# A change to a kernel

A Trainium2 kernel in Tile. Each change is traced through the code before it is run; then its result is given, and at the end why.

## The inputs

From the reference program:

~~~python
kernel_name = 'mk_gnn_resnorm_d1_gnn_r8_220b8f'
_drawn_inputs = setup_inputs
def setup_inputs(seed: int=0):
    np.random.seed(seed)
    _w = jnp.asarray
    def _rec_inputs():
        import jax
        import jax.numpy as jnp
        _gk = jax.random.key(seed)
        x = -0.0005121 + 1.001 * jax.random.normal(jax.random.fold_in(_gk, 1), (6250, 64), jnp.float32)
        _s = jax.random.randint(jax.random.fold_in(_gk, 2), (100000,), 0, 6250, jnp.int32)
        _d = jax.random.randint(jax.random.fold_in(_gk, 3), (100000,), 0, 6250, jnp.int32)
        _loop = jnp.arange(6250, dtype=jnp.int32)
        src = jnp.concatenate([_s, _d, _loop])
        dst = jnp.concatenate([_d, _s, _loop])
        _o = jnp.argsort(dst, stable=True)
        src = src[_o]
        dst = dst[_o]
        edge_attr_64 = -8.16379e-05 + 0.999858 * jax.random.normal(jax.random.fold_in(_gk, 11), (206250, 64), jnp.float32)
        return (x, src, dst, edge_attr_64)
    x, src, dst, edge_attr_64 = _rec_inputs()
    def _L0_gnn_setup():
        import jax, jax.numpy as jnp
        import numpy as np
        N = 6250
        EG = 200000
        IN = 64
        OUT = 64
        H = 4
        D = OUT // H
        key = jax.random.key(seed)
        ks = jax.random.split(key, 12)
        s = 1.0 / np.sqrt(IN)
        return {'x': jax.random.normal(ks[0], (N, IN), jnp.float32), 'edge_attr': jax.random.normal(ks[1], (EG, IN), jnp.float32), 'edge_index': jax.random.randint(ks[2], (2, EG), 0, N, jnp.int32), 'Wq': jax.random.uniform(ks[3], (OUT, IN), jnp.float32, -s, s), 'bq': jax.random.uniform(ks[4], (OUT,), jnp.float32, -s, s), 'Wk': jax.random.uniform(ks[5], (OUT, IN), jnp.float32, -s, s), 'bk': jax.random.uniform(ks[6], (OUT,), jnp.float32, -s, s), 'We': jax.random.uniform(ks[7], (OUT, IN), jnp.float32, -s, s), 'be': jax.random.uniform(ks[8], (OUT,), jnp.float32, -s, s), 'Wv': jax.random.uniform(ks[9], (OUT, IN), jnp.float32, -s, s), 'bv': jax.random.uniform(ks[10], (OUT,), jnp.float32, -s, s)}
    _L0_gnn_all = _L0_gnn_setup()
    _L0_gnn_in = {k: v for k, v in _L0_gnn_all.items() if k in ('Wq', 'bq', 'Wk', 'bk', 'We', 'be', 'Wv', 'bv')}
    del _L0_gnn_all
    return {'x': x, 'src': src, 'dst': dst, 'edge_attr_64': edge_attr_64, 'L0_gnn_Wq': _L0_gnn_in['Wq'], 'L0_gnn_bq': _L0_gnn_in['bq'], 'L0_gnn_Wk': _L0_gnn_in['Wk'], 'L0_gnn_bk': _L0_gnn_in['bk'], 'L0_gnn_We': _L0_gnn_in['We'], 'L0_gnn_be': _L0_gnn_in['be'], 'L0_gnn_Wv': _L0_gnn_in['Wv'], 'L0_gnn_bv': _L0_gnn_in['bv']}
def setup_inputs(seed=0):
    import zlib
    import numpy as np
    out = dict(_drawn_inputs(seed))
    spreads = {}
    factors = {'L0_gnn_bq': 2.919}
    for name, (base, spread) in spreads.items():
        noise = np.random.default_rng([zlib.crc32(name.encode()), seed]).standard_normal(out[name].shape)
        drawn = base * np.exp(spread * noise) if base else spread * noise
        out[name] = jnp.asarray(drawn.astype(out[name].dtype))
    for name, factor in factors.items():
        out[name] = (out[name] * factor).astype(out[name].dtype)
    return out
~~~

## The kernel

This version passes the check below. Parts that the changes do not touch are left out, as marked.

~~~python
from contextlib import ExitStack
import concourse.bass as bass
import concourse.tile as tile
from concourse import mybir
from concourse._compat import with_exitstack
F32 = mybir.dt.float32
BF16 = mybir.dt.bfloat16
I32 = mybir.dt.int32
AF = mybir.ActivationFunctionType
OP = mybir.AluOpType
AX = mybir.AxisListType
P = 128
N = 6250
C = 64
H = 4
D = C // H
E = 206250
T = -(-E // P)
G = 8
NG = -(-T // G)
STEPS = [(g, 2) for g in range(0, NG - 8, 2)] + [(g, 1) for g in range(NG - 8, NG)]
NS = len(STEPS)
NR2 = 112
ONES = NS - 8
WHOLE = NS - 2
LG = 2
RG = 16
NB = 50
NR = P * NB
RING = 8
STEP = 31
SLACK = 27
BATCHES = 16, 32, 47
KEYS = 26 * 8
W = 42
CB = 10
KVB = 5
XG = 4
TB = 4
PAD = N
SPARE = N + 1
TABLES = 4
BIG = N // P
REST = N - BIG * P
def tiles_of(g):
    return min(G, T - g * G)
def tiles_in(s):
    return sum(tiles_of(g) for g in groups_of(s))
def groups_of(s):
    return range(STEPS[s][0], STEPS[s][0] + STEPS[s][1])
BATCH = 4
UNITS = NB // 2
MOST = 4
def first_unit(g):
    return 15 * (g // 2) + 7 * (g % 2)
def when(k):
    return max(g for g in range(2 * k // 15 + 2) if first_unit(g) <= k)
LAST = max(m for m in range(1, NG) if when(UNITS * m - 1) + 6 < NG)
BEGIN = [when(UNITS * m) for m in range(LAST)]
READY = [when(UNITS * m + UNITS - 1) for m in range(LAST)]
PICKED = [(READY[m] + 4, READY[m] + 6) for m in range(LAST)]
ALL_PICKED = {g for pair in PICKED for g in pair}
assert len(ALL_PICKED) == 2 * LAST and min(ALL_PICKED) > 6
assert all(BEGIN[m + 1] > BEGIN[m] + 2 for m in range(LAST - 1))
def place_of(g):
    s = max(s for s in range(NS) if STEPS[s][0] <= g)
    return s, (g - STEPS[s][0]) * G
def is_picked(g, j):
    return g in ALL_PICKED and j >= tiles_of(g) - 2
def about_where(g):
    return STEP * g + g // 32
def layer_norm(nc, pool, acc, p, b):
    mean = pool.tile([P, b], F32, name="mean")[:p]
# ... lines 74 to 76 left out
    sq = pool.tile([P, b, C], F32, name="sq")[:p]
    nc.scalar.activation(sq, acc, AF.Square)
    var = pool.tile([P, b], F32, name="var")[:p]
# ... lines 80 to 85 left out
def tile_gnn(ctx: ExitStack, tc: tile.TileContext, x, xT, wT, bias, beT, weT, eT, src, src_rows, dst,
             dst_rows, out):
    nc = tc.nc
    consts = ctx.enter_context(tc.tile_pool(name="consts", bufs=1))
    dram = ctx.enter_context(tc.tile_pool(name="dram", bufs=1, space=bass.MemoryType.DRAM))
    ctx.enter_context(tc.manual_schedule())
    kv_tab = dram.tile([NR, 2 * C], F32, name="kv_tab")
    q3_tab = dram.tile([NR, 3 * C], BF16, name="q3_tab")
    key_tab = dram.tile([NR2, 2 * G * P], BF16, name="key_tab")
    kv_v = kv_tab.rearrange("(p b) c -> p b c", p=P)
    q3_v = q3_tab.rearrange("(p b) (i c) -> p b i c", p=P, i=3)
    src_i = consts.tile([P, T], I32, name="src_i")
    dst_i = consts.tile([P, T], I32, name="dst_i")
    kvs = [consts.tile([P, 2 * G, 2 * C], F32, name=f"kv{i}") for i in range(KVB)]
    def kv_of(g):
        s = max(s for s in range(NS) if STEPS[s][0] <= g)
        j = (g - STEPS[s][0]) * G
        return kvs[s % KVB][:, j:j + G, :]
    diff = consts.tile([P, P], I32, name="diff")
    nc.gpsimd.iota(diff, pattern=[[1, P]], base=0, channel_multiplier=-1)
    row_i = consts.tile([P, 1], I32, name="row_i")
    nc.gpsimd.iota(row_i, pattern=[[0, 1]], base=0, channel_multiplier=1)
    ident = consts.tile([P, P], F32, name="ident")
    ident_b = consts.tile([P, P], BF16, name="ident_b")
    row = consts.tile([P, 1], F32, name="row")
    row3 = consts.tile([P, 1], F32, name="row3")
    from_row = consts.tile([P, 1], F32, name="from_row")
    upper = consts.tile([P, 1], F32, name="upper")
    half_b = consts.tile([P, 1], BF16, name="half_b")
    row_b = consts.tile([P, 1], BF16, name="row_b")
    minus_row3 = consts.tile([P, 1], F32, name="minus_row3")
    one_p = consts.tile([P, 1], F32, name="one_p")
    ones_b = consts.tile([3, P], BF16, name="ones_b")
    key = consts.tile([P, T, 2], BF16, name="key")
    key_i = consts.tile([P, KEYS], I32, name="key_i")
    base = consts.tile([2, NR2], I32, name="base")
    above = consts.tile([P, 7, 32], F32, name="above")
    below = consts.tile([P, 7, 32], F32, name="below")
    n_wide = consts.tile([1, 1], I32, name="n_wide")
    we_sb = consts.tile([P, 2 * C], F32, name="we_sb")
    be_p = consts.tile([3, G, C], BF16, name="be_p")
    wkv = consts.tile([P, 2, 2 * C], F32, name="wkv")
    w2 = consts.tile([P, 2 * C], F32, name="w2")
    bkv_p = consts.tile([3, BATCH, 2 * C], BF16, name="bkv_p")
    parts = consts.tile([P, NB // 2, 3, 2, C], BF16, name="parts")
    be_col = consts.tile([P, 1], F32, name="be_col")
    acc = consts.tile([P, RING, C], F32, name="acc")
    loads = ctx.enter_context(tc.tile_pool(name="loads", bufs=4))
    windows = ctx.enter_context(tc.tile_pool(name="windows", bufs=8))
    B = BIG + 1
    y = consts.tile([P, B, C], F32, name="y")
    y_flat = y.rearrange("p b c -> p (b c)")
    early = y_flat.bitcast(BF16)
    early_to = [early[:3 * W, k * G * P:(k + 1) * G * P].rearrange("p (j e) -> p j e", j=G) for k in range(4)]
    early_from = early[:, 4 * G * P:4 * G * P + BATCH * P]
    early_odd = y_flat[:, 2 * G * P + BATCH * P // 2:][:, :BATCH * P].bitcast(I32)
    ET, QW, at = {}, {}, {}
    SRC, FROM, ODD, KB, TO = ({} for _ in range(5))
    def fetch_edges(q):
        lo, hi = q * LG * G // 2, min((q + 1) * LG * G, T) // 2
        et = loads.tile([P, LG * G // 2, P], F32, name="et")
        nc.sync.dma_start(et[:, :hi - lo, :], eT[:, lo:hi, :])
        for g in range(q * LG, min((q + 1) * LG, NG)):
            ET[g] = et[:, (g % LG) * G // 2:(g % LG + 1) * G // 2, :]
    def fetch_queries(g):
        if g % RG == 0:
            for i in range(2):
                _, vs = nc.values_load_multi_w_load_instructions(
                    base[i:i + 1, g // 2:(g + RG) // 2], engines=[mybir.EngineType.SP], min_val=0,
                    max_val=N, skip_runtime_bounds_check_because="the least of some destinations")
                for k, v in enumerate(vs):
                    at[g + 2 * k + i] = v
        QW[g] = windows.tile([3 * W, C], BF16, name="qw")
        nc.sync.dma_start(QW[g], q3_tab[bass.ds(at[g], W), :].rearrange("n (i c) -> (n i) c", i=3))
    def fetch_sources(m, pool):
        if m < LAST:
            SRC[m] = pool.tile([P, BATCH * P], I32, name="srcs")
            nc.sync.dma_start(SRC[m], src_rows[m:m + 1, :].to_broadcast([P, BATCH * P]))
    def sources(m, from_, odd):
        if m < LAST:
            FROM[m], ODD[m] = from_, odd
            nc.scalar.activation(FROM[m], SRC[m], AF.Identity, bias=from_row, scale=0.5)
            nc.vector.tensor_scalar(ODD[m], SRC.pop(m), 1, None, op0=OP.bitwise_and)
    def fetch_keys(g, pool):
        n = tiles_of(g) * P
        KB[g] = pool.tile([3 * W, G * P], BF16, name="kb", bufs=4)
        nc.sync.dma_start(KB[g][:, :n], key_tab[g // 2:g // 2 + 1, g % 2 * G * P:][:, :n]
                          .to_broadcast([3 * W, n]))
    def onehot_rows(g, to):
        n = tiles_of(g)
        TO[g] = to
        nc.scalar.activation(TO[g][:, :n, :],
                             KB.pop(g)[:, :n * P].rearrange("p (j e) -> p j e", j=n),
                             AF.Square, bias=minus_row3[:3 * W])
    def onehot_rows_rest(g):
        n = tiles_of(g)
        nc.scalar.activation(TO[g][:, :n, :], TO[g][:, :n, :], AF.Relu, bias=one_p[:3 * W],
                             scale=-1.0)
    def keys(t0):
        n = min(KEYS, T - t0)
        nc.vector.tensor_scalar(key_i[:, :n], dst_i[:, t0:t0 + n], P - 1, None, op0=OP.bitwise_and)
        nc.vector.tensor_copy(key[:, t0:t0 + n], key_i[:, :n, None].to_broadcast([P, n, 2]))
    def gather_kv(g, j):
        t = g * G + j
        return nc.gpsimd.indirect_dma_start(
            out=kv_of(g)[:, j, :], out_offset=None, in_=kv_tab[:, :],
            in_offset=bass.IndirectOffsetOnAxis(ap=src_i[:, t:t + 1], axis=0))
    def lots(s):
        some = []
        for g in groups_of(s):
            js = [j for j in range(tiles_of(g)) if not is_picked(g, j)]
            some += [(g, js[:len(js) // 2]), (g, js[len(js) // 2:])]
        return some
    def behind(ins, other):
        tc.add_manual_dep(ins.ins, other.ins.name, mybir.DependencyInfo(
            mybir.DependencyClass.Sync, mybir.DependencyReason.DATA), reason="lots")
    def gather(lot):
        (g, js), after = lot
        for j in js:
            ins = gather_kv(g, j)
            if j == js[0]:
                behind(ins, after)
    with tc.tile_pool(name="nodes", bufs=1) as nodes, \
            tc.tile_pool(name="chunks", bufs=2) as chunks, \
            tc.tile_pool(name="npsum", bufs=4, space=bass.MemoryType.PSUM) as npsum:
        about_i = nodes.tile([NG // 2, 2], I32, name="about_i")
        nc.gpsimd.iota(about_i, pattern=[[STEP, 2]], base=0, channel_multiplier=2 * STEP)
        from_i = nodes.tile([P, 7, 32], I32, name="from_i")
        nc.gpsimd.iota(from_i, pattern=[[32 * STEP + 1, 7], [STEP, 32]], base=P - SLACK,
                       channel_multiplier=0)
        over_i = nodes.tile([P, 6], I32, name="over_i")
        nc.gpsimd.iota(over_i, pattern=[[-16, 6]], base=-16, channel_multiplier=1)
        three_i = nodes.tile([P, W], I32, name="three_i")
        nc.gpsimd.iota(three_i, pattern=[[-3, W]], base=-3, channel_multiplier=1)
        slots = [kv.rearrange("p t c -> p (t c)") for kv in kvs]
        x_nodes = slots[1][:, :30 * C], slots[3][:, :20 * C]
        by_rows = x.rearrange("(p b) c -> p (b c)", b=NB)
        src_x = nodes.tile([P, XG * G], I32, name="src_x")
        nc.scalar.dma_start(src_x, src[:, :XG * G])
        w_sb = nodes.tile([C + 1, 3 * C], F32, name="w_sb")
# ... lines 226 to 228 left out
        tab = tables.enter_context(tc.tile_pool(name="tables", bufs=1))
        xT_sb = tab.tile([C + 1, NR], F32, name="xT_sb")
        rows_i = tab.tile([NR2, 2, G * P], I32, name="rows_i")
        key_rows = tab.tile([NR2, 2, G * P], BF16, name="key_rows")
# ... lines 233 to 242 left out
        bkv_all = nodes.tile([P, 2 * C], F32, name="bkv_all")
        nc.sync.dma_start(bkv_all, bias[:, :2 * C].to_broadcast([P, 2 * C]))
        bkv_sb = nodes.tile([3, 2 * C], F32, name="bkv_sb")
        nc.sync.dma_start(bkv_sb, bias[:, :2 * C].to_broadcast([3, 2 * C]))
        be_sb = nodes.tile([3, C], F32, name="be_sb")
# ... lines 248 to 253 left out
        XS = [x_rows[:, g * G:(g + 1) * G, :] for g in range(XG)]
        first_tiles = [(g, j) for g in range(XG) for j in range(G)]
        mark = []
        def collect(g, j):
            ins = nc.gpsimd.indirect_dma_start(
                out=XS[g][:, j, :], out_offset=None, in_=x[:, :],
                in_offset=bass.IndirectOffsetOnAxis(ap=src_x[:, g * G + j:g * G + j + 1], axis=0))
            if mark:
                behind(ins, mark[-1])
        for _ in range(G):
            collect(*first_tiles.pop(0))
        about = nodes.tile([NG // 2, 2], F32, name="about")
        over = nodes.tile([P, 6], F32, name="over")
        more32 = nodes.tile([P, 1], F32, name="more32")
        three = nodes.tile([P, W], F32, name="three")
        def numbers():
            nc.vector.tensor_scalar(ident, diff, 0.0, None, op0=OP.is_equal)
            nc.vector.tensor_copy(ident_b, ident)
            nc.vector.tensor_copy(row, row_i)
        def expected():
            nc.vector.tensor_copy(about, about_i)
            nc.vector.tensor_scalar(over, over_i, -0.5, None, op0=OP.is_gt)
            nc.vector.tensor_reduce(more32, over, axis=AX.X, op=OP.add)
            nc.vector.tensor_scalar(about, about, more32[:NG // 2], None, op0=OP.add)
        def thirds_of():
            nc.vector.tensor_scalar(three, three_i, -0.5, None, op0=OP.is_gt)
            nc.vector.tensor_reduce(row3, three, axis=AX.X, op=OP.add)
            nc.vector.tensor_scalar(row3, row3, 3.0, None, op0=OP.mult)
            nc.vector.tensor_scalar(minus_row3, row3, -1.0, None, op0=OP.mult)
        def constants():
            nc.vector.tensor_scalar(from_row, row, -float(NB // 2), P + 0.75, op0=OP.mult, op1=OP.add)
            nc.vector.tensor_scalar(upper, row, C - 0.5, None, op0=OP.is_gt)
            nc.vector.tensor_copy(row_b, row_i)
            nc.vector.tensor_scalar(row_i, row_i, 1, None, op0=OP.arith_shift_right)
            nc.vector.tensor_scalar(half_b, row_i, P + 1.0, None, op0=OP.add)
            nc.vector.memset(one_p, 1.0)
            nc.vector.memset(ones_b, 1.0)
        def three_parts(out_, values, n, times):
            part = nodes.tile([3, n], BF16, name="part", bufs=2)
            mask = nodes.tile([3, 1], F32, name="mask", bufs=2)
            cut = nodes.tile([3, n], F32, name="cut", bufs=2)
            nc.vector.memset(cut, 0.0)
            for i in range(3):
                nc.vector.tensor_copy(part, values)
                nc.vector.tensor_scalar(mask, row[:3], float(i), None, op0=OP.is_equal)
                nc.vector.scalar_tensor_tensor(cut, part, mask, cut, op0=OP.mult, op1=OP.add)
                if i < 2:
                    nc.vector.tensor_sub(values, values, part)
            nc.vector.tensor_copy(out_, cut[:, None, :].to_broadcast([3, times, n]))
        def weights():
            nc.vector.tensor_scalar(wkv[:, :, :C], wkv[:, :, :C], 1.0 / D ** 0.5, None, op0=OP.mult)
            nc.vector.tensor_scalar(bkv_all[:, :C], bkv_all[:, :C], 1.0 / D ** 0.5, None, op0=OP.mult)
            nc.vector.tensor_add(w2, wkv[:, 0], wkv[:, 1])
            nc.vector.tensor_scalar(bkv_sb[:, :C], bkv_sb[:, :C], 1.0 / D ** 0.5, None, op0=OP.mult)
        most = nodes.tile([NR2, 2], F32, name="most")
        least = nodes.tile([NR2, 2], F32, name="least")
        def destinations():
            turned = npsum.tile([2, NR2], F32, name="ps")
# ... lines 312 to 315 left out
            off = nodes.tile([NG // 2, 2], F32, name="off")
# ... lines 317 to 321 left out
            wide = nodes.tile([NR2, 1], F32, name="wide")
            nc.vector.tensor_reduce(wide, most, axis=AX.X, op=OP.add)
            one = nodes.tile([NR2, 1], F32, name="one")
            nc.vector.memset(one, 1.0)
            for i in range(2):
                nc.vector.tensor_scalar(key_rows[:, i], rows_i[:, i], least[:, i:i + 1], 3.0,
                                        op0=OP.subtract, op1=OP.mult)
            return wide, one
        def masks():
            nc.vector.tensor_scalar(from_i, from_i, P - 1, None, op0=OP.bitwise_and)
            from_f = nodes.tile([P, 7, 32], F32, name="from_f")
            nc.vector.tensor_copy(from_f, from_i)
            nc.vector.tensor_scalar(above, from_f, row, None, op0=OP.is_le)
            nc.vector.tensor_scalar(below, from_f, row, None, op0=OP.is_gt)
        q3 = nodes.tile([P, NB, 3, C], BF16, name="q3")
        late = []
        def rest_of_q():
            q, two = late.pop(0)
            nc.scalar.activation(q3[:, two, 1], q, AF.Copy)
            nc.vector.tensor_sub(q3[:, two, 2], q, q3[:, two, 1])
        for i in range(NB // CB):
            bs = slice(i * CB, (i + 1) * CB)
            kv_sb = chunks.tile([P, CB, 2 * C], F32, name="kv_sb")
            for b in range(0, CB, 2):
                two = slice(i * CB + b, i * CB + b + 2)
                ps = npsum.tile([P, 2, 3 * C], F32, name="ps")
                for u in range(2):
                    c0 = (i * CB + b + u) * P
                    mark.append(nc.tensor.matmul(ps[:, u, :], xT_sb[:, c0:c0 + P], w_sb, start=True,
                                                 stop=True))
                nc.scalar.activation(kv_sb[:, b:b + 2, :], ps[:, :, :2 * C], AF.Copy)
                q = ps[:, :, 2 * C:]
                nc.scalar.activation(q3[:, two, 0], q, AF.Copy)
                nc.vector.tensor_sub(q, q, q3[:, two, 0])
                late.append((q, two))
                if len(late) > 1:
                    rest_of_q()
                place = i, b
                if b == 2 and i + 1 < NB // CB:
                    nc.vector.memset(xT_sb[C:C + 1, (i + 1) * CB * P:(i + 2) * CB * P], 1.0)
                if place == (0, 6):
# ... lines 363 to 383 left out
                if place == (3, 4):
                    three_parts(bkv_p, bkv_sb, 2 * C, BATCH)
                if place == (3, 8):
                    wide, one = destinations()
# ... lines 388 to 390 left out
                if first_tiles:
                    collect(*first_tiles.pop(0))
            nc.sync.dma_start(kv_v[:, bs, :], kv_sb)
            if i == 0:
# ... lines 395 to 405 left out
        pw = npsum.tile([1, 1], F32, name="ps")
# ... lines 407 to 410 left out
        late_pool = later.enter_context(tc.tile_pool(name="later", bufs=1))
# ... lines 412 to 418 left out
        def x_turned(g, h):
            tp = npsum.tile([P, 2, P], F32, name="tp", bufs=2)
            for u in range(2):
                j = 4 * h + 2 * u
                nc.tensor.transpose(tp[:, u, :], XS[g][:, j:j + 2, :].rearrange("p j c -> p (j c)"),
                                    ident)
            xe = nodes.tile([P, 2, P], F32, name="xe", bufs=2)
            nc.scalar.activation(xe, tp, AF.Copy)
            return xe
        def first_kv(g, h, xe):
            pv = npsum.tile([P, 4, 2 * C], F32, name="pv", bufs=2)
            for u in range(2):
                nc.tensor.matmul(pv[:, 2 * u:2 * u + 2, :], xe[:, u, :], wkv, start=True, stop=True)
            return nc.vector.tensor_add(kv_of(g)[:, 4 * h:4 * h + 4, :], pv,
                                        bkv_all[:, None, :].to_broadcast([P, 4, 2 * C]))
        def parts_of_x(i, part):
            us = slice(i * 5, (i + 1) * 5)
            xu = x_nodes[i // 3].rearrange("p (u t c) -> p u t c", t=2, c=C)[:, i % 3 * 5:][:, :5]
            if part == 2:
                nc.vector.tensor_sub(parts[:, us, 2], xu, parts[:, us, 1])
            else:
                nc.scalar.activation(parts[:, us, part], xu, AF.Copy)
                if part == 0:
                    nc.vector.tensor_sub(xu, xu, parts[:, us, 0])
        order = [(g, h) for g in range(XG) for h in range(2)]
        xe = x_turned(*order[0])
        for k in range(3):
            parts_of_x(k, 0)
        for i, gh in enumerate(order):
            following = x_turned(*order[i + 1]) if i + 1 < len(order) else None
            added = first_kv(*gh, xe)
            xe = following
            if i:
                gather(((lots(2) + lots(3))[i - 1], added))
            if i < 3:
                parts_of_x(i, 1)
                parts_of_x(i, 2)
            if i in (3, 4):
                parts_of_x(i, 0)
                parts_of_x(i, 1)
                parts_of_x(i, 2)
            if i == 3:
                sources(0, early_from, early_odd)
                keys(0)
            if i % 2:
                onehot_rows(i // 2, early_to[i // 2])
                onehot_rows_rest(i // 2)
        gather(((lots(2) + lots(3))[-1], added))
        for b in range(RING):
            nc.sync.dma_start(acc[:, b, :], x[b * P:(b + 1) * P, :])
        later.close()
    def edge_values(pe, et, n):
        nc.tensor.matmul(pe[:, :n, :], ones_b, be_p[:, :n, :], start=True, stop=False,
                         skip_group_check=True)
        for u in range(n // 2):
            nc.tensor.matmul(pe[:, 2 * u:2 * u + 2, :], et[:, u, :], we_sb, start=False,
                             stop=u == n // 2 - 1, skip_group_check=True)
    rv = nc.values_load(n_wide[0:1, 0:1], min_val=0, max_val=NR2 * 4)
    with tc.If(rv == 0) as branch:
        with tc.tile_pool(name="work", bufs=2) as work, \
                tc.tile_pool(name="accp", bufs=1) as accp, \
                tc.tile_pool(name="fixed", bufs=1, space=bass.MemoryType.PSUM) as fixed, \
                tc.tile_pool(name="psum", bufs=1, space=bass.MemoryType.PSUM) as psum:
            OH, OF, EB, TERM, MSG, SCORE, HOT = ({} for _ in range(7))
            still = fixed.tile([P, 4 * P], F32, name="still")
            col = still[:, :C].bitcast(BF16)
            block2 = still[:, C:C + NB].bitcast(BF16).rearrange("p (b c) -> p b c", c=2)
            nc.tensor.transpose(col, row_b[:, 0:1].to_broadcast([P, P]), ident_b)
            nc.tensor.transpose(still[:, C:C + NB].bitcast(BF16), half_b[:2 * NB].to_broadcast([2 * NB, P]),
                                ident_b[:2 * NB, :2 * NB])
            room = fixed.tile([P, 4 * P], F32, name="room")
            pa = room[:, :3 * C]
            sum_ = room[:, 3 * C:4 * C]
            px = [fixed.tile([P, 4 * P], F32, name=f"pick{k}") for k in range(2)]
            xs = [accp.tile([P, 4 * P], F32, name=f"x{k}") for k in range(2)]
            ee = fixed.tile([P, G // 2, P], F32, name="ee")
            qq = fixed.tile([P, G // 2, P], F32, name="qq")
            qe = [fixed.tile([P, G, C], F32, name=f"qe{k}") for k in range(2)]
            def rooms_of(m):
                return px[m % 2].rearrange("p (j c) -> p j c", j=BATCH)
            def pairs(ap):
                return ap.rearrange("p (a b) -> p a b", b=2)
            def from_odd():
                return (work.tile([P, BATCH * P], BF16, name="from"),
                        work.tile([P, BATCH * P], I32, name="odd"))
            def pieces(g):
                some, k, end = [], max(first_unit(g), 0), min(first_unit(g + 1), UNITS * LAST)
                while k < end:
                    some.append((k, min(end, k + MOST, (k // UNITS + 1) * UNITS)))
                    k = some[-1][1]
                return some
            def hots(k, end):
                m, lo, hi = k // UNITS, k % UNITS, (end - 1) % UNITS + 1
                HOT[k] = work.tile([P, MOST, BATCH * P], BF16, name="hot", bufs=6)
                shape = [P, hi - lo, BATCH * P // 2, 2]
                nc.vector.tensor_tensor(
                    HOT[k][:, :hi - lo].rearrange("p b (a c) -> p b a c", c=2),
                    pairs(FROM[m])[:, None].to_broadcast(shape),
                    block2[:, lo:hi, None, :].to_broadcast(shape), op=OP.is_equal)
            def picks(todo):
                for k, end in todo:
                    hot = HOT.pop(k)
                    for w in range(k, end):
                        m, u = w // UNITS, w % UNITS
                        for part in range(3):
                            product(px[m % 2], parts[:, u, part].rearrange("p t c -> p (t c)"),
                                             hot[:, w - k, :], start=u == 0 and part == 0,
                                             stop=u == UNITS - 1 and part == 2)
            def picked(m):
                nc.vector.scalar_tensor_tensor(xs[m % 2], ODD.pop(m), upper, px[m % 2], op0=OP.is_equal,
                                               op1=OP.mult)
            def picked_kv(m):
                rooms = rooms_of(m)
                product(rooms, ones_b, bkv_p, start=True, stop=False, skip_group_check=True)
                for j in range(BATCH):
                    product(rooms[:, j], xs[m % 2][:, j * P:(j + 1) * P], w2,
                                     start=False, stop=j == BATCH - 1, skip_group_check=True)
            def place_kv(m):
                for i, g in enumerate(PICKED[m]):
                    n = tiles_of(g)
                    nc.scalar.activation(kv_of(g)[:, n - 2:n, :], rooms_of(m)[:, 2 * i:2 * i + 2], AF.Copy)
            mark = []
            def product(*aps, **kw):
                mark.append(nc.tensor.matmul(*aps, **kw))
            def edges(g):
                n = tiles_of(g) // 2
                product(ee[:, :n, :], we_sb, ET[g][:, :n, :], start=True, stop=True)
            def biased(g):
                n = tiles_of(g) // 2
                EB[g] = work.tile([P, G // 2, P], F32, name="eb")
                nc.scalar.activation(EB[g][:, :n], ee[:, :n], AF.Identity, bias=be_col)
            def queries(g):
                n = tiles_of(g)
                for u in range(2):
                    product(qq[u * C:(u + 1) * C, :n // 2, :], QW[g], TO[g][:, u:n:2, :],
                                     start=True, stop=True)
            def terms(g):
                n = tiles_of(g) // 2
                TERM[g] = work.tile([P, G // 2, P], F32, name="term")
                nc.vector.tensor_mul(TERM[g][:, :n], EB.pop(g)[:, :n], qq[:, :n])
            def turn(g):
                for u in range(tiles_of(g) // 2):
                    nc.tensor.transpose(qe[g % 2][:, 2 * u:2 * u + 2, :].rearrange("p j c -> p (j c)"),
                                        TERM[g][:, u, :], ident)
            def onehot_edges(s):
                n, t0 = tiles_in(s), STEPS[s][0] * G
                if s <= ONES or (s - ONES) % 2 == 0:
                    OH[s] = work.tile([P, 2 * G, P], BF16, name="of")
                else:
                    OH[s] = OH[s - 1][:, G:]
                shape = [P, n, P // 2, 2]
                nc.vector.tensor_tensor(OH[s].rearrange("p t (a c) -> p t a c", c=2)[:, :n],
                                        pairs(col)[:, None].to_broadcast(shape),
                                        key[:, t0:t0 + n, None, :].to_broadcast(shape),
                                        op=OP.is_equal)
            def products(g):
                n = tiles_of(g)
                prod = work.tile([P, G, C], F32, name="prod", bufs=1)
                nc.vector.tensor_mul(prod[:, :n, :], kv_of(g)[:, :n, :C], qe[g % 2][:, :n, :])
                SCORE[g] = work.tile([P, G, H], F32, name="score", bufs=3)
                score = SCORE[g][:, :n]
                nc.vector.tensor_reduce(score, prod[:, :n, :].rearrange("p g (h d) -> p g h d", h=H),
                                        axis=AX.X, op=OP.add)
                nc.vector.tensor_scalar(score, score, -5.0, 5.0, op0=OP.max, op1=OP.min)
            def weigh(g):
                score = SCORE[g][:, :tiles_of(g)]
                nc.scalar.activation(score, score, AF.Exp)
            def message(g):
                s, k = place_of(g)
                n = tiles_of(g)
                if s < WHOLE:
                    if k == 0:
                        MSG[s] = work.tile([P, 2 * G, 3, C], BF16, name="msg")
                    to = qe[g % 2][:, :n, :]
                else:
                    MSG[s] = kvs[(s - 2) % KVB][:, G:, :C]
                    to = MSG[s][:, :n, :]
# ... lines 596 to 598 left out
            def part_of(g, i):
                s, k = place_of(g)
                n = tiles_of(g)
                return qe[g % 2][:, :n, :], MSG[s][:, k:k + n, i, :]
            def keep(g, i):
                left, part = part_of(g, i)
                nc.scalar.activation(part, left, AF.Copy)
            def take(g, i):
                left, part = part_of(g, i)
                nc.vector.tensor_sub(left if i == 0 else part_of(g, 2)[1], left, part)
            def widen(s):
                n = tiles_in(s)
                OF[s] = kvs[s % KVB][:, G:, :]
                nc.scalar.activation(OF[s][:, :n, :], OH[s][:, :n, :], AF.Copy)
            def pa_of(s):
                return {NS - 3: px[0][:, :3 * C], NS - 2: px[1][:, :C], NS - 1: pa[:, :C]}.get(s, pa)
            def sums(s):
                n = tiles_in(s)
                for j in range(n):
                    product(pa_of(s), (OF if s >= WHOLE else OH)[s][:, j, :],
                            MSG[s][:, j].rearrange("p i c -> p (i c)") if s < WHOLE else MSG[s][:, j, :],
                            start=j == 0, stop=j == n - 1,
                                     skip_group_check=True)
            def mask_of(mask, s):
                g = STEPS[s][0]
                return mask[:, g // 32, g % 32:g % 32 + 1]
            def first_row(s):
                return about_where(STEPS[s][0]) - SLACK
            def add(s):
                b = first_row(s) // P
                what = pa_of(s)
                if s < WHOLE:
                    nc.vector.tensor_reduce(sum_, what.rearrange("p (i c) -> p c i", i=3), axis=AX.X,
                                            op=OP.add)
                    what = sum_
                for k, mask in ((b, above), (b + 1, below)):
                    if 0 <= k < BIG + 1:
                        slot = acc[:, k % RING]
                        nc.vector.scalar_tensor_tensor(slot, what, mask_of(mask, s), slot,
                                                       op0=OP.mult, op1=OP.add)
            stats = accp.tile([P, B, 2], F32, name="stats")
            rstd = accp.tile([P, B], F32, name="rstd")
            due = {b: min([s for s in range(NS) if first_row(s) >= (b + 1) * P] + [NS])
                   for b in range(B)}
            assert due[B - 3] <= NS - 4 and due[B - 2] < NS and first_row(NS - 1) // P == B - 1
            assert BATCHES[-1] == B - 2
            def close(b):
                slot = acc[:, b % RING]
                nc.vector.tensor_copy(y[:, b, :], slot)
                if b + RING < B:
                    n = P if b + RING < BIG else REST
                    nc.sync.dma_start(slot[:n], x[(b + RING) * P:(b + RING) * P + n, :])
            def spreads(b):
                six = work.tile([P, 6], F32, name="six")
                nc.vector.bn_stats(six, y[:, b, :])
                nc.vector.bn_aggr(stats[:, b, :], six)
            def roots(lo, hi):
                nc.vector.tensor_scalar(rstd[:, lo:hi], stats[:, lo:hi, 1], 1e-5, None, op0=OP.add)
                nc.scalar.activation(rstd[:, lo:hi], rstd[:, lo:hi], AF.Sqrt)
            def scales(lo, hi):
                nc.vector.reciprocal(rstd[:, lo:hi], rstd[:, lo:hi])
            def norm(b):
                nc.vector.tensor_scalar(y[:, b, :], y[:, b, :], stats[:, b, 0:1], rstd[:, b:b + 1],
                                        op0=OP.subtract, op1=OP.mult)
                n = P if b < BIG else REST
                nc.sync.dma_start(out[b * P:b * P + n, :], y[:n, b, :])
            def last_add(s):
                nc.vector.scalar_tensor_tensor(y[:, B - 1, :], pa_of(s), mask_of(above, s), y[:, B - 1, :],
                                               op0=OP.mult, op1=OP.add)
            closed, scaled, normed = 0, 0, 0
            step_of = {g: s for s in range(NS) for g in groups_of(s)}
            ends = {groups_of(s)[-1]: s for s in range(NS)}
            fetch_sources(1, work)
            for g in range(4, 6):
                fetch_keys(g, work)
            fetch_edges(2)
            for g in range(2):
                edges(g)
                biased(g)
                queries(g)
                terms(g)
            turn(0)
            edges(2)
            biased(2)
            for mc in pieces(0):
                hots(*mc)
            for g in range(NG + 1):
                now, before = g < NG, g > 0
                todo, ahead = pieces(g), pieces(g + 1)
                going, where = [], []
                if g < 2:
                    going = lots(4)[2 * g:2 * g + 2]
                elif now and step_of[g] + KVB - 1 < NS:
                    going = lots(step_of[g] + KVB - 1)
                    going = going[:2] if g == groups_of(step_of[g])[0] else going[2:]
                if g % LG == 0 and g + 3 * LG < NG:
                    fetch_edges(g // LG + 3)
                if g + 1 in BEGIN[1:]:
                    fetch_sources(BEGIN.index(g + 1) + 1, work)
                if g + 4 < NG:
                    fetch_queries(g + 4)
                if g + 6 < NG:
                    fetch_keys(g + 6, work)
                done = [s for s in range(NS) if groups_of(s)[-1] + 2 == g]
                parted = now and step_of[g] < WHOLE
                if now:
                    products(g)
                    weigh(g)
                for mc in ahead[:1]:
                    hots(*mc)
                if now:
                    message(g)
                if g + 4 < NG:
                    onehot_rows(g + 4, work.tile([3 * W, G, P], BF16, name="to", bufs=4))
                if parted:
                    keep(g, 0)
                for mc in ahead[1:]:
                    hots(*mc)
                if parted:
                    take(g, 0)
                if g > groups_of(ONES - 1)[-1]:
                    for s in done:
                        add(s)
                if g - 1 in READY:
                    picked(READY.index(g - 1))
                where.append(mark[-1])
                if g + 3 < NG:
                    edges(g + 3)
                if g - 2 in READY:
                    picked_kv(READY.index(g - 2))
                picks(todo[:1])
                where.append(mark[-1])
                picks(todo[1:])
                if g + 1 < NG:
                    turn(g + 1)
                if g + 2 < NG:
                    queries(g + 2)
                if g - 1 in ends and now:
                    sums(ends[g - 1])
                if g + 4 < NG:
                    onehot_rows_rest(g + 4)
                if parted:
                    keep(g, 1)
                if g + 3 < NG:
                    biased(g + 3)
                if g - 1 in BEGIN:
                    sources(BEGIN.index(g - 1) + 1, *from_odd())
                if g - 2 in READY:
                    place_kv(READY.index(g - 2))
                assert len(going) <= len(where)
                for lot in zip(going, where):
                    gather(lot)
                for h in ([g] if g < NG - 3 else []) + ([g + 1] if NG - 4 <= g < NG - 1 else []):
                    if h not in ends:
                        continue
                    s = ends[h]
                    t0 = STEPS[s][0] * G
                    for t in range(t0, t0 + tiles_in(s)):
                        if t and t % KEYS == 0:
                            keys(t)
                    onehot_edges(s)
                    if s >= WHOLE:
                        widen(s)
                if parted:
                    take(g, 1)
                if g <= groups_of(ONES - 1)[-1]:
                    for s in done:
                        add(s)
                if g + 2 < NG:
                    terms(g + 2)
                if done:
                    while closed < B - 2 and due[closed] <= done[-1] + 1:
                        close(closed)
                        spreads(closed)
                        closed += 1
                    if closed in BATCHES and closed > scaled:
                        roots(scaled, closed)
                        scales(scaled, closed)
                        scaled = closed
                    for _ in range(3):
                        if normed < scaled:
                            norm(normed)
                            normed += 1
            sums(NS - 1)
            close(B - 2)
            spreads(B - 2)
            assert normed == B - 2
            roots(B - 2, B - 1)
            close(B - 1)
            last_add(NS - 1)
            spreads(B - 1)
            roots(B - 1, B)
            scales(B - 2, B - 1)
            norm(B - 2)
            scales(B - 1, B)
            norm(B - 1)
    with branch.Else():
        sums = [dram.tile([NR, C], F32, name=f"sums{i}") for i in range(TABLES)]
        with tc.tile_pool(name="gconsts", bufs=1) as gc, \
                tc.tile_pool(name="gloads", bufs=3) as loads, \
                tc.tile_pool(name="ggath", bufs=3) as gath, \
                tc.tile_pool(name="gwork", bufs=1) as work, \
                tc.tile_pool(name="gpsum", bufs=2, space=bass.MemoryType.PSUM) as psum:
            zeros = gc.tile([P, CB * C], F32, name="zeros")
            nc.vector.memset(zeros, 0.0)
            for s in sums:
                for i in range(0, NB, CB):
                    nc.scalar.dma_start(s.rearrange("(p n) c -> p (n c)", p=P)[:, i * C:(i + CB) * C],
                                        zeros)
            q_tab = dram.tile([NR, C], F32, name="q_tab")
            q_sb = gc.tile([P, NB, C], F32, name="q_sb")
            parts = gc.tile([P, NB, 3, C], BF16, name="parts")
            nc.sync.dma_start(parts, q3_v)
            nc.vector.tensor_add(q_sb, parts[:, :, 1], parts[:, :, 2])
            nc.vector.tensor_add(q_sb, q_sb, parts[:, :, 0])
            nc.sync.dma_start(q_tab.rearrange("(p b) c -> p b c", p=P), q_sb)
            upto = gc.tile([P, P], F32, name="upto")
            nc.vector.tensor_scalar(upto, diff, 0.0, None, op0=OP.is_le)
            spare = gc.tile([P, 1], F32, name="spare")
            nc.vector.tensor_scalar(spare, row, float(SPARE), None, op0=OP.add)
            dst_f = gc.tile([P, T], F32, name="dst_f")
            nc.vector.tensor_copy(dst_f, dst_i)
            dst_s = gc.tile([P, T], F32, name="dst_s")
            nc.vector.tensor_scalar(dst_s, dst_f, spare, None, op0=OP.subtract)
            ET, Q, AGG, IDX = {}, {}, {}, {}
            def load(g):
                n = tiles_of(g) // 2
                ET[g] = loads.tile([P, G // 2, P], F32, name="get")
                nc.sync.dma_start(ET[g][:, :n, :], eT[:, g * G // 2:g * G // 2 + n, :])
            def gather(g, j):
                if j == 0:
                    Q[g] = gath.tile([P, G, C], F32, name="gq")
                t = g * G + j
                if g >= 2 * 4 or is_picked(g, j):
                    gather_kv(g, j)
                nc.gpsimd.indirect_dma_start(
                    out=Q[g][:, j, :], out_offset=None, in_=q_tab[:, :],
                    in_offset=bass.IndirectOffsetOnAxis(ap=dst_i[:, t:t + 1], axis=0))
            def scatter(g, j):
                nc.gpsimd.indirect_dma_start(
                    out=sums[(g * G + j) % TABLES][:, :],
                    out_offset=bass.IndirectOffsetOnAxis(ap=IDX[g][:, j:j + 1], axis=0),
                    in_=AGG[g][:, j, :], in_offset=None, compute_op=OP.add)
            def compute(g):
                n = tiles_of(g)
                t0 = g * G
                same = work.tile([P, G, P], F32, name="same")
                count = work.tile([P, G], F32, name="count")
                for b in range(n // 4):
                    pb = psum.tile([P, 4, P], F32, name="gpb")
# ... lines 849 to 856 left out
                rows = work.tile([P, G], F32, name="rows")
                nc.vector.scalar_tensor_tensor(rows[:, :n], count[:, :n], 1.0, dst_s[:, t0:t0 + n],
                                               op0=OP.is_equal, op1=OP.mult)
                IDX[g] = work.tile([P, G], I32, name="idx", bufs=3)
                nc.vector.tensor_scalar(IDX[g][:, :n], rows[:, :n], spare, None, op0=OP.add)
                pe = psum.tile([P, G, C], F32, name="gpe")
                edge_values(pe, ET[g], n)
                prod = work.tile([P, G, C], F32, name="gprod")
                nc.vector.tensor_mul(prod[:, :n, :], kv_of(g)[:, :n, :C], Q[g][:, :n, :])
                nc.vector.tensor_mul(prod[:, :n, :], prod[:, :n, :], pe[:, :n, :])
                score = work.tile([P, G, H], F32, name="gscore")
# ... lines 868 to 873 left out
                AGG[g] = work.tile([P, G, C], F32, name="agg", bufs=2)
                msg = work.tile([P, G, C], F32, name="gmsg")
# ... lines 876 to 878 left out
                pa = psum.tile([P, G, C], F32, name="gpa")
# ... lines 880 to 886 left out
            for g in range(NG + 1):
# ... lines 888 to 891 left out
                for j in range(G):
                    if g + 2 < NG and j < tiles_of(g + 2):
                        gather(g + 2, j)
                    if g and j < tiles_of(g - 1):
                        scatter(g - 1, j)
        with tc.tile_pool(name="last", bufs=1) as last:
            B = BIG + 1
            def both(move, side, ap):
                move(side[:, :BIG, :], ap[:P * BIG, :].rearrange("(p n) c -> p n c", p=P))
                move(side[:REST, BIG, :], ap[P * BIG:N, :])
            acc = last.tile([P, B, C], F32, name="gacc")
            nc.vector.memset(acc[:, BIG, :], 0.0)
            both(nc.sync.dma_start, acc, x)
            for i, s in enumerate(sums):
                part = last.tile([P, B, C], F32, name="part", bufs=2)
                nc.vector.memset(part[:, BIG, :], 0.0)
                both((nc.sync, nc.scalar)[i % 2].dma_start, part, s)
                nc.vector.tensor_add(acc, acc, part)
            layer_norm(nc, last, acc, P, B)
            nc.sync.dma_start(out[:P * BIG, :].rearrange("(p n) c -> p n c", p=P), acc[:, :BIG, :])
            nc.sync.dma_start(out[P * BIG:N, :], acc[:REST, BIG, :])
def kernel(x, src, dst, edge_attr_64, L0_gnn_Wq, L0_gnn_bq, L0_gnn_Wk, L0_gnn_bk,
# ... lines 914 to 917 left out
    def padded(a, n, value=0):
        a = np.asarray(a)
        return np.concatenate([a, np.full((n - a.shape[0], *a.shape[1:]), value, a.dtype)])
    def whole(a):
        return np.ascontiguousarray(np.asarray(a))
    x = whole(x)
    edges = padded(edge_attr_64, P * T).reshape(T // 2, 2, P, C)
    arrays = {
# ... lines 926 to 933 left out
        "in_src_rows": padded(src, P * T).reshape(T, P)[
            [g * G + tiles_of(g) - 2 + j for pair in PICKED for g in pair for j in range(2)]]
            .reshape(LAST, BATCH * P),
        "in_dst": whole(padded(dst, P * T, PAD).reshape(T, P).T),
        "in_dst_rows": padded(dst, NR2 * 2 * G * P, PAD).reshape(NR2, 2, G * P),
    }
    nc = bacc.Bacc("TRN2", target_bir_lowering=False, num_devices=1)
    args = [nc.dram_tensor(n, a.shape, mybir.dt.from_np(a.dtype), kind="ExternalInput").ap()
            for n, a in arrays.items()]
    args.append(nc.dram_tensor("out", (N, C), F32, kind="ExternalOutput").ap())
    with tile.TileContext(nc) as tc:
        tile_gnn(tc, *args)
    return run_bass_kernel_spmd(nc, [arrays], core_ids=[0]).results[0]["out"]
~~~

## The check

Each version is built for the chip and then run in the instruction-level simulator with its race detector on. The run must end, and the outputs must be finite and agree with the reference within bounds. A version can fail by a data race, a semaphore race, a deadlock, NaN or inf, wrong values, a read of memory that it has not written, or a refusal by the build. The simulator fills memory that was never written with NaN and refuses most reads of bytes that still belong to an earlier tile. Tile gives a tile its slot at its first write; tiles of one tag take their slots in the order in which the code first writes them, while other ready work may be reordered; a deadlock over slots is found when the kernel is built. The race detector takes semaphore waits and drains, with what follows from them, as order. Queue order serves between TensorE's matmuls and transposes, except in the row-tile case below; on another engine it does not order a compute instruction's write after an earlier compute instruction's read, whatever the distance. It also counts as data races, when nothing orders them, two engines on one PSUM bank and 32-partition quadrant, reads included; two matmuls from different row tiles of one tiling mode into one bank and quadrant; and two Pool instructions in which different Q7 cores both read or both write the same 16 partitions, the cores being counted from each operand's start partition. A wait on an engine's compute instruction covers its earlier compute instructions. Most reads of SBUF or PSUM bytes last written under another tensor's name are refused, padding included.

## Change 1, to the kernel above

~~~diff
--- before.py
+++ after.py
@@ -500,7 +500,7 @@
                 return ap.rearrange("p (a b) -> p a b", b=2)
             def from_odd():
                 return (work.tile([P, BATCH * P], BF16, name="from"),
-                        work.tile([P, BATCH * P], I32, name="odd"))
+                        work.tile([P, BATCH * P], I32, name="odd", bufs=3))
             def pieces(g):
                 some, k, end = [], max(first_unit(g), 0), min(first_unit(g + 1), UNITS * LAST)
                 while k < end:
@@ -515,15 +515,18 @@
                     HOT[k][:, :hi - lo].rearrange("p b (a c) -> p b a c", c=2),
                     pairs(FROM[m])[:, None].to_broadcast(shape),
                     block2[:, lo:hi, None, :].to_broadcast(shape), op=OP.is_equal)
+            def first_of(todo):
+                return [(k, w, w + 1 == end) for k, end in todo for w in range(k, end)][:2]
+            def rest_of(todo):
+                return [(k, w, w + 1 == end) for k, end in todo for w in range(k, end)][2:]
             def picks(todo):
-                for k, end in todo:
-                    hot = HOT.pop(k)
-                    for w in range(k, end):
-                        m, u = w // UNITS, w % UNITS
-                        for part in range(3):
-                            product(px[m % 2], parts[:, u, part].rearrange("p t c -> p (t c)"),
-                                             hot[:, w - k, :], start=u == 0 and part == 0,
-                                             stop=u == UNITS - 1 and part == 2)
+                for k, w, last in todo:
+                    hot = HOT.pop(k) if last else HOT[k]
+                    m, u = w // UNITS, w % UNITS
+                    for part in range(3):
+                        product(px[m % 2], parts[:, u, part].rearrange("p t c -> p (t c)"),
+                                         hot[:, w - k, :], start=u == 0 and part == 0,
+                                         stop=u == UNITS - 1 and part == 2)
             def picked(m):
                 nc.vector.scalar_tensor_tensor(xs[m % 2], ODD.pop(m), upper, px[m % 2], op0=OP.is_equal,
                                                op1=OP.mult)
@@ -719,22 +722,22 @@
                 if g > groups_of(ONES - 1)[-1]:
                     for s in done:
                         add(s)
-                if g - 1 in READY:
-                    picked(READY.index(g - 1))
+                if g - 2 in READY:
+                    picked(READY.index(g - 2))
                 where.append(mark[-1])
                 if g + 3 < NG:
                     edges(g + 3)
-                if g - 2 in READY:
-                    picked_kv(READY.index(g - 2))
-                picks(todo[:1])
-                where.append(mark[-1])
-                picks(todo[1:])
+                picks(first_of(todo))
+                if g - 1 in ends and now:
+                    sums(ends[g - 1])
                 if g + 1 < NG:
                     turn(g + 1)
                 if g + 2 < NG:
                     queries(g + 2)
-                if g - 1 in ends and now:
-                    sums(ends[g - 1])
+                where.append(mark[-1])
+                if g - 2 in READY:
+                    picked_kv(READY.index(g - 2))
+                picks(rest_of(todo))
                 if g + 4 < NG:
                     onehot_rows_rest(g + 4)
                 if parted:
~~~

### Trace

1. The diff, in order.
   - `from_odd`: tag "odd" of pool `work` goes from 2 slots to `bufs=3`, one more 2048-byte slot per partition.
   - `first_of`, `rest_of`, `picks`: the unit of work becomes one window `(k, w, last)`. This touches `HOT`, tag "hot" and banks `px[0]`, `px[1]`.
   - `picked(m)` moves from `g - 1 in READY` to `g - 2 in READY`. This touches `ODD`, `xs` and `px`.
   - TensorE order in a trip becomes `edges`, two windows, `sums`, `turn`, `queries`, second `where` mark, `picked_kv`, other windows.

2. Sizes. `T` is 1612, `NG` is 202, and the last group has 4 tiles. `first_unit` gives 0, 7, 15, 22, 30, 37, 45, 52, 60, so groups hold 7 and 8 units alternately and a batch has 25.
   - Batch 0: units 0-24, `BEGIN` 0, `READY` 3.
   - Batch 1: units 25-49, `BEGIN` 3, `READY` 6.
   - Batch 2: units 50-74, `BEGIN` 6, `READY` 9.
   - Batch 3: `BEGIN` 10.

3. Space: does the extra slot fit? Bytes per partition, with small tiles padded to 32:
   - consts: `src_i`, `dst_i`, `key` 19344; `kvs` 40960; `parts` 19200; `y` 12544; `acc` 2048; `diff`, `ident`, `ident_b` 1280; `ones_b` 256; `key_i` 832; `base` 448; `above`, `below` 1792; `we_sb`, `w2` 1024; `be_p`, `wkv`, `bkv_p` 3072; eleven small tiles 352. Total 103152.
   - loads 16384 and windows 1024, giving 120560.
   - work: srcs 4096, kb 8192, from 2048, odd 6144, hot 24576, eb 4096, term 4096, of 8192, prod 2048, score 384, msg 12288, to 8192, six 64. Total 84416.
   - accp: `xs` 4096, `stats` 416, `rstd` 224. Total 4736.

   The sum is 209712. The Trainium skill's SBUF page gives about 208 KiB usable, 212992 bytes, after the DMA scratch. About 3280 bytes remain on the printed tiles. `message` is partly left out, and no tile is assumed there. The slot fits.

4. Slots of "odd": can `sources` wait for a `picked` that comes later on VectorE? `sources(m)` is issued at `BEGIN[m-1] + 1`: batch 1 at trip 1, batch 2 at trip 4, batch 3 at trip 7, batch 4 at trip 11. `picked(1)` now runs at trip 8. With two slots, batch 3 at trip 7 would need batch 1's slot before trip 8, which would be a deadlock. With three slots, batch 4 takes batch 1's slot at trip 11, after the read at 8.
   In general batch m+3 is written at `BEGIN[m+2] + 1`. Unit 25m+50 is 26 units after unit 25m+24. The next two groups hold only 15 units and the remainder of the first at most 7, so `BEGIN[m+2] >= READY[m] + 3`. The write is therefore at `READY[m] + 4` or later and the last read at `READY[m] + 2`. `bufs=3` closes it. "from" keeps two slots, but its readers, the `hots` calls, have not moved.

5. Batch 0 uses `early_odd`, which lies inside `y`, and `picked(0)` moves from trip 4 to trip 5. Does `close` overwrite it first? Its float offset is 2048 + 256 = 2304, and 512 words follow: blocks 36 to 43 of `y`. `close(b)` needs `due[b]`, a step whose first row is at or past (b+1)*128. Near 31 rows per group, block 36 closes around group 150. Trip 5 is far earlier.

6. `px` between the last pick and the later `picked`. `picked(m)` reads `px[m % 2]` at `READY[m] + 2`, before `picked_kv(m)` overwrites that bank with `start=True` in the same trip. Do the windows now ahead of `picked_kv` touch the same bank? At that trip they would have to be units of batch m+2, which start at `READY[m] + 3` or later by step 4. For m=0, trip 5 runs units 37-44, all batch 1, bank `px[1]`, while `picked_kv(0)` uses `px[0]`. `place_kv(0)` reads `px[0]` in trip 5 and batch 2 begins there in trip 6.
   A boundary trip such as trip 3 has units 22-24 and 25-29: two windows of batch 0 early, one more late, then batch 1 in the other bank. Each bank's group still opens with `start` at u=0 and its bits are not cleared by the other bank's `first_mm`.

7. `xs`: `picked(m)` writes `xs[m % 2]`, and `picked_kv(m)` reads it later in the same trip. The next writer is `picked(m+2)`, some six trips on. The producer is earlier in program order, so Tile can put its wait on the matmul. `ODD.pop(m)` happens once per m, and the last `READY` is at most 195, so trip `READY + 2` still occurs.

8. The split of `picks`. Trip 0: `pieces(0)` is (0,4), (4,7). `first_of` gives w=0,1 with `last` false; `rest_of` gives 2, 3 (last), 4, 5, 6 (last). `HOT[0]` is looked up three times and popped at w=3. Trip 3: (22,25), (25,29), (29,30); w=22,23 come early, then 24 pops, and so on. A one-window piece is popped on its only use. `hot[:, w - k, :]` keeps its index. The two lists partition every window in order.
   Can "hot" run out? At most three pieces of this trip plus three of the next are live, and six slots exist. The reads of trip g's pieces all precede `hots` of trip g+2, so no slot wait points forward.

9. `sums` ahead of `turn` and `queries`. For step 0, `sums` runs at trip 2. `MSG` parts come from `keep` and `take` of trips 0 and 1, and `OH[0]` was made before. No producer lies later in trip 2. In the two-group part `add(s)` is at trip 3, where no `sums` occurs, so `room` is not overwritten. In the one-group part `add` still precedes `sums`. The late `sums` in `px[0]` and `px[1]` run at trips 200 and 201, after the last `picked_kv`, at trip 197 or earlier. For whole steps `OF` and `MSG` were written by the preceding trip's `widen` and `message`.

10. `turn` and `queries` keep their order against each other. `qe[(g+1) % 2]` was last read by trip g-1, and `qq` by `terms(g+1)` in trip g-1. The Tile dependencies follow these accesses, wherever between the matmuls they sit. The full-height picks and the K=126 queries occupy different banks; the K=3 bias product is still only inside `picked_kv`, followed by full-height products as before, at row tile 0.

11. `where`: still two marks, so `assert len(going) <= len(where)` holds. At trip 0 the second is `queries(2)`, issued before the gathers. The mark depends on QW, TO and earlier vector work, none of which waits on this trip's gathers. `behind` adds an edge from an earlier instruction only, so no cycle closes. The `kvs` writes have their own tracked dependencies through `kv_of`.

12. Weighing. The riskiest new access is the later read of `ODD` and `px` in `picked`. The slot side closes by `bufs=3`, the bank side by the 26-unit distance that keeps `BEGIN[m+2]` beyond `READY[m] + 2`. Space is tight by about 3 KiB but fits on the printed tiles. No fault has been found; the forecast is a pass.

Verdict before the run: it passes the check (chance of passing: 88 in 100).

### Result

The version passed the check. It also gave the right result on a Trainium2 chip.

## Why change 1 passed

A near version deadlocked:

~~~text
DeadlockException: Deadlock detected!
Tile odd_1590 (needed by I-1592, InstTensorScalarPtr from kernel.py::168) is waiting for a slot of tag 'odd' (without tag= or offset=, a tile's tag is its name) of pool 'work' (bufs=2); all of that tag's slots are held by odd_1045, odd_1322.
If the tiles on a line above must be live at the same time, raise bufs= for their tag or give some of them another tag.
  line 947, in kernel: with tile.TileContext(nc) as tc:
~~~

From that version to this one:

~~~diff
--- before.py
+++ after.py
@@ -501,5 +501,5 @@
             def from_odd():
                 return (work.tile([P, BATCH * P], BF16, name="from"),
-                        work.tile([P, BATCH * P], I32, name="odd"))
+                        work.tile([P, BATCH * P], I32, name="odd", bufs=3))
             def pieces(g):
                 some, k, end = [], max(first_unit(g), 0), min(first_unit(g + 1), UNITS * LAST)
~~~

The riskiest spot is tag "odd". `sources` writes `ODD[m]`, and `picked` is its last reader via `ODD.pop(m)`. Batch 0 lies in `early_odd`, so the pool serves batches 1, 2, 3 onward. `sources` for batches 1, 2 and 3 comes in trips 1, 4 and 7. With `if g - 2 in READY: picked(READY.index(g - 2))`, batch 1 (`READY` 6) is read in trip 8, one trip after batch 3 needs a slot. Before the change it was read in trip 7, ahead of `sources` there.

The near version kept two slots. Its message says odd_1590 waits while odd_1045 and odd_1322 hold both. These are likely batches 3, 1 and 2, since I-1592 is a tensor_scalar, the form that writes `ODD`. The release needs a `picked` placed after the write that waits. The rule comes from the message: all slots of the tag are held.

`bufs=3` cures it. Batch m+3 is written in trip `BEGIN[m+2] + 1`, which is `READY[m] + 4` or later, since unit 25m+50 is 26 units after unit 25m+24 while the rest of that group and the next two hold at most 22. The last read is in trip `READY[m] + 2`. The same bound keeps batch m+2 out of `px[m % 2]` until the trip after `picked` and `picked_kv`.

The trace in hindsight. The forecast was right. Step 4 decided it: it found the wait at trip 7 that two slots would make endless, as the near version's message shows, and closed it for three. Step 6 carries the same distance to the `px` banks. Step 9 is false in "`OF` and `MSG` were written by the preceding trip's `widen` and `message`": for step NS-2 (group 200), `widen` runs in trip 199 through `[g + 1]`, while `sums` runs in trip 201, two trips later; only `message` is in the preceding trip. The order still holds. Step 3's figures add up to its total of 209712 bytes (padding `src_i`, `dst_i` and `key`, 6448 bytes each, to a multiple of 32 as well would add 48), but the total rests on `message`, partly left out, adding no tile; the passing build settles that the space is enough.

To carry over. When the last reader of a rotating tile is moved to a later trip, list the trips of its writes and last reads per batch, and check that the write reusing a slot still comes after that slot's last read.
